# Group-normalised window attention with relative position bias and LoRA-merged qkv weights

A Trainium2 kernel in raw Bass, and a series of changes to it. Each change is traced through the code, then its result is given.

`prepare` merges the LoRA factors into the qkv weights, scales the weights and splits them into fp16 high and low parts. `attend` then works on pairs of images: each engine walks its own step list through `sequence`, where a step with offset `old` handles pair q - old in round q, so several pairs are in flight at once. Tensor computes the projections, relative-position terms, output transposes and group statistics into a ring of `BANKS` PSUM banks, each reused only after the `read` count of its previous user, and the scores and probability products into `score` and `o_ps`. Scalar makes the exponentials and most of the high halves, Vector the reductions, the low halves and head 1's high half of `split`, SP the DMA transposes, and Pool clears the padded buffers and takes the inverse deviation. Semaphores whose awaited counts grow with the pair and step number order these engines.

## The inputs

The reference program's inputs, by name, type and shape:

~~~text
x: float32 [64, 14, 14, 768]
L0_conv_qkv_w: float32 [2304, 768]
L0_conv_qkv_b: float32 [2304]
L0_conv_proj_w: float32 [768, 768]
L0_conv_proj_b: float32 [768]
L0_conv_la_q: float32 [4, 768]
L0_conv_lb_q: float32 [768, 4]
L0_conv_la_v: float32 [4, 768]
L0_conv_lb_v: float32 [768, 4]
L0_conv_rel_pos_h: float32 [27, 64]
L0_conv_rel_pos_w: float32 [27, 64]
~~~

## The kernel

This version passes the check below. Parts that the changes do not touch are left out, as marked.

~~~python
from contextlib import ExitStack
import concourse.bass as bass
from concourse import mybir
F32 = mybir.dt.float32
F16 = mybir.dt.float16
U32 = mybir.dt.uint32
ALU = mybir.AluOpType
ACT = mybir.ActivationFunctionType
AX = mybir.AxisListType
RMAX = bass.bass_isa.ReduceOp.max
B, H, W, C = 64, 14, 14, 768
NH, HD = 12, 64
LORA = 4
GROUPS = 32
EPS = 1e-5
PAIRS = B // 2
TOK = H * W
HALF = TOK // 2
ROWS = 112
KEYS = 128
BANKS = 5
NT = 2 * TOK
CT = C // 128
HP = NH // 2
GP = C // GROUPS
SW = H * 2 * HP
RC = 3
RCH = (H + RC - 1) // RC
YS = 2
HEADS_A = 5
REL_ONE = 4096.0
REL_EXP = float(8.0 / REL_ONE)
SCALE = HD ** -0.5
def each(kind, old, *ks):
    return [(kind, old, k) for k in ks]
PE_ORDER = (
# ... lines 37 to 47 left out
    + each("S", 0, 11) + each("P", 0, 9) + each("K", -1, 0) + each("Y", 1, 5) + each("Z", 1, 4))
def soft(u):
    return each("N", 0, u) + each("T", 0, u)
ACT_ORDER = (
    each("Y", 2, 5) + each("U", -1, 1) + soft(0) + each("V", 0, 0)
    + each("K", 0, 1) + each("P", 1, 11) + soft(1) + each("V", 0, 1)
    + each("Y", 1, 0) + each("I", -1, 0) + each("N", 0, 2) + each("K", 0, 2) + each("T", 0, 2) + each("I", -1, 1)
    + each("Y", 1, 1) + each("P", 0, 1) + soft(3) + each("Y", 1, 2)
    + each("V", 0, 2) + soft(4) + each("K", 0, 3)
    + each("Q", -1, 0) + each("P", 0, 3) + soft(5) + each("V", 0, 3) + each("LD", -2, 0)
    + each("Q", -1, 1) + each("N", 0, 6) + each("K", 0, 4) + each("T", 0, 6)
    + each("Q", -1, 2) + each("P", 0, 5) + soft(7) + each("V", 0, 4)
    + each("Q", -1, 3) + soft(8) + each("Q", -1, 4)
    + each("Q", -1, 5) + each("P", 0, 7) + each("N", 0, 9) + each("K", 0, 5) + each("T", 0, 9) + each("R", -1, 0)
    + each("Y", 1, 3)
    + each("R", -1, 1, 2) + each("N", 0, 10) + each("R", -1, 3, 4) + each("T", 0, 10) + each("V", 0, 5)
    + each("Y", 1, 4) + each("U", -2, 0) + each("P", 0, 9) + each("N", 0, 11) + each("K", -1, 0) + each("T", 0, 11))
DVE_ORDER = (
    each("S", 0, 0) + each("D", -1, 1) + soft(0) + each("V", 0, 0) + each("Z", 2, 4, 5)
    + each("S", 0, 1) + each("G", -1, 1) + each("K", 0, 1) + each("P", 1, 11) + each("E", -1, 0) + soft(1)
    + each("G", -1, 2) + each("V", 0, 1) + each("H", -1, 0)
    + each("S", 0, 2) + each("H", -1, 1) + each("N", 0, 2) + each("K", 0, 2) + each("T", 0, 2) + each("L", -1, 0)
    + each("S", 0, 3) + each("Z", 1, 0) + each("P", 0, 1) + each("L", -1, 1) + soft(3)
    + each("S", 0, 4) + each("V", 0, 2) + each("Z", 1, 1) + soft(4) + each("K", 0, 3)
    + each("S", 0, 5) + each("Z", 1, 2) + each("Q", -1, 0) + each("P", 0, 3) + soft(5) + each("V", 0, 3)
    + each("S", 0, 6) + each("Q", -1, 1) + each("N", 0, 6) + each("K", 0, 4) + each("T", 0, 6) + each("A", -2, 0)
    + each("S", 0, 7) + each("Q", -1, 2) + each("P", 0, 5) + soft(7) + each("V", 0, 4) + each("A", -2, 1)
    + each("S", 0, 8) + each("Q", -1, 3) + each("G", -2, 0) + soft(8) + each("Q", -1, 4) + each("B", -2, 0)
    + each("S", 0, 9) + each("Q", -1, 5) + each("P", 0, 7) + each("N", 0, 9) + each("K", 0, 5) + each("T", 0, 9)
    + each("R", -1, 0)
    + each("S", 0, 10) + each("R", -1, 1, 2) + each("N", 0, 10) + each("R", -1, 3, 4) + each("T", 0, 10) + each("V", 0, 5)
    + each("S", 0, 11) + each("Z", 1, 3) + each("P", 0, 9) + each("N", 0, 11) + each("K", -1, 0) + each("T", 0, 11)
    + each("B", -2, 1) + each("D", -2, 0))
POOL_ORDER = each("G", -1, 1)
SP_ORDER = (
# ... lines 83 to 94 left out
PER_PAIR = {"Q": 6, "K": 6, "V": 6, "R": RCH, "Y": 6, "Z": 6, "G": 3}
def sequence(order, pairs):
    return [(kind, q - old, k) for q in range(-2, pairs + 2) for kind, old, k in order if 0 <= q - old < pairs]
def ring_plan(pairs):
    users = [step for step in sequence(PE_ORDER, pairs) if step[0] in PER_PAIR]
    bank = {step: n % BANKS for n, step in enumerate(users)}
    user_before = {step: users[n - BANKS] for n, step in enumerate(users) if n >= BANKS}
    return bank, user_before
def wait(eng, sem, count):
    if count > 0:
        eng.wait_ge(sem, count)
def build(nc, x, qkv_w, qkv_b, proj_w, proj_b, la_q, lb_q, la_v, lb_v, rel_h, rel_w, out, pairs=PAIRS):
    V, A, T, G = nc.vector, nc.scalar, nc.tensor, nc.gpsimd
    with ExitStack() as keep:
        def sb(stack, name, shape, dt):
            return stack.enter_context(nc.sbuf_tensor(name, shape, dt))
# ... lines 111 to 126 left out
        x_in = keep.enter_context(nc.semaphore("x_in"))
# ... lines 128 to 131 left out
def prepare(nc, g):
# ... lines 133 to 135 left out
    NR = 2 * H - 1
    with ExitStack() as own:
# ... lines 138 to 151 left out
        ring = own.enter_context(nc.psum_tensor("prep_ring", [128, 4, 512], F32))
        lora_ps = own.enter_context(nc.psum_tensor("lora_ps", [128, 4, 512], F32))
        sem = lambda name: own.enter_context(nc.semaphore(name))
# ... lines 155 to 167 left out
        def _(sp):
            sp.dma_start(la[:, 0, :], g["la_q"]).then_inc(lora_in, 16)
            sp.dma_start(la[:, 1, :], g["la_v"]).then_inc(lora_in, 16)
            sp.dma_start(lb[:, 0], g["lb_q"].rearrange("(p j) r -> p j r", j=CT)).then_inc(lora_in, 16)
            sp.dma_start(lb[:, 1], g["lb_v"].rearrange("(p j) r -> p j r", j=CT)).then_inc(lora_in, 16)
            for i, src in ((0, g["qkv_w"][0:C]), (1, g["qkv_w"][C:2 * C]), (2, g["qkv_w"][2 * C:3 * C]),
                           (3, g["proj_w"])):
                sp.dma_start(stage[:, CT * i:CT * i + CT, :],
                             src.rearrange("(j p) c -> p j c", p=128)).then_inc(w_in[i], 16)
            sp.dma_start(g["x_sb"][:, :, :], g["x_rows"][0]).then_inc(g["x_in"], 16)
        @block.scalar
        def _(act):
            act.dma_start(bias[:, 0:18], g["qkv_b"].rearrange("(j p) -> p j", p=128),
                          allow_slow_non_contiguous=True).then_inc(small_in, 16)
            act.dma_start(bias[:, 18:24], g["proj_b"].rearrange("(j p) -> p j", p=128),
                          allow_slow_non_contiguous=True).then_inc(small_in, 16)
            for copy in range(2):
                act.dma_start(rel[:, 0, copy, :], g["rel_h"]).then_inc(small_in, 16)
                act.dma_start(rel[:, 1, copy, :], g["rel_w"]).then_inc(small_in, 16)
            act.wait_ge(scaled, 1)
            for n, (grp, t, j0) in enumerate(turns):
                act.wait_ge(turned, n + 1)
                A.activation(w_hi[:, t, 128 * j0:128 * j0 + 384], ring[:, n % 4, 0:384], ACT.Copy,
                             scale=inv[:, grp:grp + 1]).then_inc(hi_made, 1)
            act.wait_ge(rel_ps_done, 1)
            for ax in range(2):
                A.activation(rel16[:, 0, ax, :], lora_ps[:, ax, 0:TOK], ACT.Copy,
                             scale=inv[:, 4:5]).then_inc(rel_hi_made, 1)
        @block.gpsimd
        def _(pool):
            count = [0]
            def step(ins):
                count[0] += 1
                ins.then_inc(pool_step, 1)
                pool.wait_ge(pool_step, count[0])
            step(G.memset(ident[:, :], 0.0))
            step(G.affine_select(out=ident[:, :], in_=ident[:, :], compare_op=ALU.not_equal, fill=1.0, base=0,
                                 pattern=[[-1, 128]], channel_multiplier=1))
            step(G.memset(gmean[:, :], 1.0 / (GP * TOK)))
            step(G.memset(pick[:, :, :], 0.0))
            step(G.affine_select(out=pick[:, :, :], in_=pick[:, :, :], compare_op=ALU.not_equal, fill=1.0,
                                 base=1 - H, pattern=[[-1, H], [1, H]], channel_multiplier=1))
            step(G.memset(onehot[:, :], 0.0))
            for quad in range(4):
                view = onehot[:, :].rearrange("p (h w) -> p h w", h=H)
                pattern = [[-1, H], [0, W]] if quad % 2 == 0 else [[0, H], [-1, W]]
                for part in range(2):
                    step(G.affine_select(out=view, in_=view, compare_op=ALU.not_equal, fill=REL_ONE,
                                         base=-(32 * quad + 16 * part), pattern=pattern, channel_multiplier=1))
            step(G.memset(mask[:, :], 0.0))
            for at in range(16, 128, 16):
                step(G.affine_select(out=mask[:, :], in_=mask[:, :], compare_op=ALU.is_ge,
                                     fill=float(at // 16 % 2), base=at - 1, pattern=[[0, 1]],
                                     channel_multiplier=-1))
            G.memset(mx[:, :], 0.0).then_inc(consts_made, 1)
            pool.wait_ge(maxima, 1)
            G.partition_all_reduce(top[:, :], mx[:, :], 128, RMAX).then_inc(reduced, 1)
        @block.vector
        def _(dve):
            count = [0]
            def step(ins):
                count[0] += 1
                ins.then_inc(dve_step, 1)
                dve.wait_ge(dve_step, count[0])
# ... lines 232 to 235 left out
            def maximum(i):
                V.tensor_reduce(mx[:, i:i + 1], stage[:, CT * i:CT * i + CT, :], AX.XY, ALU.max,
                                apply_absolute_value=True)
# ... lines 239 to 266 left out
            step(V.tensor_tensor(mx[:, 0:3], mx[:, 0:3], bmx[:, 0:3], ALU.max))
            V.tensor_scalar(mx[:, :], mx[:, :], 1e-30, None, ALU.max).then_inc(maxima, 1)
            dve.wait_ge(reduced, 1)
            step(V.tensor_tensor(pw[:, :].bitcast(U32), top[:, :].bitcast(U32), expo[:, :], ALU.bitwise_and))
# ... lines 271 to 282 left out
            for n, (grp, t, j0) in enumerate(turns):
                dve.wait_ge(hi_made, n + 1)
                V.scalar_tensor_tensor(w_lo[:, t, 128 * j0:128 * j0 + 384], ring[:, n % 4, 0:384],
                                       inv[:, grp:grp + 1], w_hi[:, t, 128 * j0:128 * j0 + 384],
                                       ALU.mult, ALU.subtract).then_inc(lo_made, 1)
            for ax in range(2):
                dve.wait_ge(rel_hi_made, ax + 1)
                V.scalar_tensor_tensor(rel16[:, 1, ax, :], lora_ps[:, ax, 0:TOK], inv[:, 4:5],
                                       rel16[:, 0, ax, :], ALU.mult, ALU.subtract).then_inc(rel_lo_made, 1)
            dve.wait_ge(rel_lo_made, 2)
            for part, table in enumerate((rt_hi, rt_lo)):
# ... lines 294 to 298 left out
        @block.tensor
        def _(pe):
            pe.wait_ge(lora_in, 16 * 4)
            pe.wait_ge(pool_step, 2)
            for which in range(2):
                for j in range(CT):
                    last = T.transpose(ring[0:LORA, 2 * which + j // 4, 128 * (j % 4):128 * (j % 4) + 128],
                                       lb[:, which, j, :], ident[:, :])
            last.then_inc(lb_turned, 1)
            pe.wait_ge(lbT_made, 4)
            for n, j in enumerate(lora_tiles):
                if n >= 2:
                    pe.wait_ge(merged, n - 1)
                which, jj = n // CT, n % CT
                for half in range(2):
                    last = T.matmul(lora_ps[:, 2 * (n % 2) + half, 0:384],
                                    lbT[:, which, 128 * jj:128 * jj + 128],
                                    la[:, which, 384 * half:384 * half + 384], start=True, stop=True)
                last.then_inc(lora_done, 1)
            pe.wait_ge(merged, 12)
            pe.wait_ge(small_in, 16 * 6)
            pe.wait_ge(pool_step, 5)
            for ax in range(2):
                last = T.matmul(lora_ps[:, ax, 0:TOK], rel[:, ax, :, :].rearrange("r c d -> r (c d)"),
                                pick[:, :, :].rearrange("r a b -> r (a b)"), start=True, stop=True)
            last.then_inc(rel_ps_done, 1)
            pe.wait_ge(w_in[1], 16)
            pe.wait_ge(w_in[3], 16)
            for n, (grp, t, j0) in enumerate(turns):
                if n >= 4:
                    pe.wait_ge(lo_made, n - 3)
                for i in range(3):
                    last = T.transpose(ring[:, n % 4, 128 * i:128 * i + 128],
                                       stage[:, j0 + i, 128 * t:128 * t + 128], ident[:, :])
                last.then_inc(turned, 1)
def attend(nc, g, pairs):
# ... lines 335 to 342 left out
    with ExitStack() as own:
        S = lambda name, shape, dt: sb(own, name, shape, dt)
        sem = lambda name: own.enter_context(nc.semaphore(name))
# ... lines 346 to 351 left out
        qw_hi, qw_lo = columns[:, 0], columns[:, 1]
        squares = xs[0:HALF].rearrange("p a b c -> p (a b c)").bitcast(F32).rearrange("p (b c) -> p b c", b=4)
        k_hi = S("k_hi", [128, 2, NT], F16)
        k_lo = S("k_lo", [128, 2, NT], F16)
        rel_sb = S("rel_sb", [128, HP, NT], F16)
        rel_q = S("rel_q", [128, HP, NT], F16)
        rel_part = S("rel_part", [128, 2, RC * SW], F16)
        v_split = S("v_split", [128, 2, 2, 4, KEYS], F16)
        v_tok = S("v_tok", [128, 2, 2, 4, 128], F16)
        prob = S("prob", [HALF, 2, 2, TOK], F32)
        split = S("split", [ROWS, 2, 2, 2, 2, 2, KEYS], F16)
        turned = S("turned", [128, 2, 2, 2, 2, 2, ROWS], F16)
        o_hi = S("o_hi", [128, 2, HP, NT], F16)
        o_lo = S("o_lo", [128, 2, HP, NT], F16)
# ... lines 366 to 369 left out
        row_sum = S("row_sum", [HALF, 2, 4], F32)
        row_inv = S("row_inv", [HALF, 2, 4], F32)
        sums = S("sums", [HALF, 2, GROUPS], F32)
        mean = S("mean", [HALF, 2, GROUPS], F32)
# ... lines 374 to 377 left out
        diagonal = S("diagonal", [2 * GROUPS, 2 * GROUPS], F32)
        ones = S("ones", [2 * GROUPS, HALF], F32)
        ring = own.enter_context(nc.psum_tensor("ring", [128, BANKS, 512], F32))
        score = own.enter_context(nc.psum_tensor("score", [128, 2, 512], F32))
        o_ps = own.enter_context(nc.psum_tensor("o_ps", [128, 512], F32))
        y_in = [sem(f"y_in{i}") for i in range(YS)]
        y_out = [sem(f"y_out{i}") for i in range(YS)]
        rel_copied_a, rel_copied_b = sem("rel_copied_a"), sem("rel_copied_b")
        done = {k: sem(f"done_{k}") for k in PER_PAIR}
        read = {k: sem(f"read_{k}") for k in PER_PAIR}
        hi_made = {k: sem(f"hi_made_{k}") for k in ("Q", "K", "V", "R")}
        scores_done, neg_max_made, exps_done = sem("scores_done"), sem("neg_max_made"), sem("exps_done")
        head0_hi_made, head1_hi_made, split_made = sem("head0_hi_made"), sem("head1_hi_made"), sem("split_made")
        xs_zeroed, v_zeroed, split_zeroed, ones_made = sem("xs_zeroed"), sem("v_zeroed"), sem("split_zeroed"), sem("ones_made")
        sp_go = sem("sp_go")
        v_in = [sem("v_in0"), sem("v_in1")]
        turned_in = [sem("turned_in0"), sem("turned_in1")]
        pv_done, o_hi_made, o_lo_made = sem("pv_done"), sem("o_hi_made"), sem("o_lo_made")
        row_max_made, row_inv_made = sem("row_max_made"), sem("row_inv_made")
        minus_half_made = sem("minus_half_made")
        summed, centred, squared = sem("summed"), sem("centred"), sem("squared")
        inv_dev_made, diagonal_made = sem("inv_dev_made"), sem("diagonal_made")
        normed, xs_hi_made, xs_lo_made, xn_in = sem("normed"), sem("xs_hi_made"), sem("xs_lo_made"), sem("xn_in")
        bank_of, user_before = ring_plan(pairs)
        block = own.enter_context(nc.Block())
        @block.sync
        def _(sp):
            def copy_rel(heads, copied):
                for head in range(2):
                    for ax in range(2):
                        at = 64 * head + 32 * ax
                        sp.dma_start(rel_q[at:at + 32, heads],
                                     rel_sb[64 * ax + 32 * head:64 * ax + 32 * head + 32, heads]).then_inc(copied, 16)
            for kind, p, k in sequence(SP_ORDER, pairs):
                if kind == "CA":
                    wait(sp, read["R"], RCH * p + RCH)
                    wait(sp, scores_done, 12 * (p - 1) + 2 * HEADS_A)
                    copy_rel(slice(0, HEADS_A), rel_copied_a)
                elif kind == "CB":
                    wait(sp, read["R"], RCH * p + RCH)
                    wait(sp, scores_done, 12 * p)
                    copy_rel(slice(HEADS_A, HP), rel_copied_b)
                elif kind == "VT":
                    wait(sp, read["V"], 6 * p + k + 1)
                    sp.sem_inc(sp_go, 1)
                    if 12 * p + 2 * k - 2 > 0:
                        wait(sp, pv_done, 12 * p + 2 * k - 2)
                        sp.sem_inc(sp_go, 1)
                    sp.dma_start_transpose(v_tok[:, k % 2].rearrange("p a b d -> p (a b) d"),
                                           v_split[:, k % 2].rearrange("d a b k -> d (a b k)")).then_inc(v_in[k % 2], 16)
                elif kind == "T":
                    wait(sp, split_made, 12 * p + k + 1)
                    sp.sem_inc(sp_go, 1)
                    sp.dma_start_transpose(turned[:, k % 2].rearrange("p a b c d r -> p (a b c d) r"),
                                           split[:, k % 2].rearrange("r a b c d k -> r (a b c d k)")
                                           ).then_inc(turned_in[k % 2], 16)
                elif kind == "XT":
                    part, image = k // 2, k % 2
                    wait(sp, xs_lo_made if part else xs_hi_made, 2 * p + image + 1)
                    sp.sem_inc(sp_go, 1)
                    sp.dma_start_transpose(xn[:, p % 2, part, 2 * image:2 * image + 2].rearrange("p b c r -> p (b c) r"),
                                           xs[0:ROWS, part, 2 * image:2 * image + 2].rearrange("r b c -> r (b c)")
                                           ).then_inc(xn_in, 16)
                elif kind == "ST":
                    wait(sp, read["Z"], 6 * p + k + 1)
                    sp.dma_start(out_rows[p][:, :, 128 * k:128 * k + 128], y_sb[:, k % YS]).then_inc(y_out[k % YS], 16)
                elif kind == "LY":
                    wait(sp, y_out[k % YS], 16 * (CT // YS) * p + 16 * (k // YS))
                    sp.dma_start(y_sb[:, k % YS], x_rows[p][:, :, 128 * k:128 * k + 128]).then_inc(y_in[k % YS], 16)
            for slot in range(YS):
                sp.wait_ge(y_out[slot], 16 * (CT // YS) * pairs)
        @block.tensor
        def _(pe):
            for step in sequence(PE_ORDER, pairs):
                kind, p, k = step
                par = p % 2
                if kind in PER_PAIR:
                    bank = bank_of[step]
                    if step in user_before:
                        before, p_before, k_before = user_before[step]
                        wait(pe, read[before], PER_PAIR[before] * p_before + k_before + 1)
                if kind in ("Q", "K", "V"):
                    j = CT * "QKV".index(kind) + k
                    for c in range(CT):
                        if kind == "Q" and k == 0 and c == 0:
                            wait(pe, xn_in, 64 * p + 64)
                        for part, (w, xx) in enumerate(((w_hi, 0), (w_hi, 1), (w_lo, 0))):
                            last = T.matmul(ring[:, bank, 0:NT], w[:, c, 128 * j:128 * j + 128],
# ... lines 466 to 468 left out
                elif kind == "R":
                    if k == 0:
                        wait(pe, read["Q"], 6 * p + 6)
                    T.matmul(ring[:, bank, 0:2], w_hi[:, 0, 0:128], w_hi[:, 0, 0:2], start=True, stop=True)
                    n_rows = min(RC, H - RC * k)
# ... lines 474 to 489 left out
                elif kind == "S":
                    hp, image = k // 2, k % 2
                    if k == 0:
                        wait(pe, rel_copied_a, 64 * p + 64)
                    if k == 2 * HEADS_A:
                        wait(pe, rel_copied_b, 64 * p + 64)
                    wait(pe, read["K"], 6 * p + hp + 1)
                    wait(pe, exps_done, 12 * p + k)
                    c0 = TOK * image
                    keys = slice(c0, c0 + TOK)
                    for half in range(2):
                        qs = slice(c0 + HALF * half, c0 + HALF * half + HALF)
                        to = slice(TOK * half, TOK * half + TOK)
                        for part, (stat, kk) in enumerate((
                                (q_hi[:, par, hp], k_hi[:, hp % 2, keys]), (q_lo[:, par, hp], k_hi[:, hp % 2, keys]),
                                (q_hi[:, par, hp], k_lo[:, hp % 2, keys]), (rel_q[:, hp], onehot))):
                            for head in range(2):
                                rows = slice(64 * head, 64 * head + 64)
                                last = T.matmul(score[0:HALF, head, to], stat[rows, qs], kk[rows, :],
                                                start=(part == 0), stop=(part == 3))
                    last.then_inc(scores_done, 1)
                elif kind == "P":
                    hp, image = k // 2, k % 2
                    wait(pe, turned_in[image], 96 * p + 16 * hp + 16)
                    wait(pe, v_in[hp % 2], 48 * p + 16 * (hp // 2) + 16)
                    if image == 0:
                        wait(pe, o_lo_made, 6 * p + hp)
                    c0 = TOK * image
                    for kh in range(2):
                        for part, (vv, pp) in enumerate(((0, 0), (0, 1), (1, 0))):
                            for head in range(2):
                                rows = slice(64 * head, 64 * head + 64)
                                last = T.matmul(o_ps[rows, c0:c0 + TOK], v_tok[0:HALF, hp % 2, vv, 2 * image + kh, rows],
                                                turned[0:HALF, image, pp, head, :, kh, 0:HALF],
                                                start=(kh == 0 and part == 0), stop=(kh == 1 and part == 2))
                    last.then_inc(pv_done, 1)
                elif kind == "Y":
                    if k == 0:
                        wait(pe, o_lo_made, 6 * p + 6)
                    j = 3 * CT + k
                    for c in range(HP):
                        for part, (w, oo) in enumerate(((w_hi, o_hi), (w_hi, o_lo), (w_lo, o_hi))):
                            last = T.matmul(ring[:, bank, 0:NT], w[:, c, 128 * j:128 * j + 128], oo[:, par, c, :],
                                            start=(c == 0 and part == 0), stop=(c == HP - 1 and part == 2))
                    last.then_inc(done[kind], 1)
                elif kind == "Z":
                    wait(pe, read["Y"], 6 * p + k + 1)
                    for i in range(4):
                        last = T.transpose(ring[0:HALF, bank, 128 * i:128 * i + 128],
                                           yT[:, HALF * i:HALF * i + HALF], ident[:, :])
                    last.then_inc(done[kind], 1)
                elif kind == "G":
                    if k < 2:
                        wait(pe, summed, 4 * p + 2 * k + 2)
                    else:
                        if p == 0:
                            pe.wait_ge(ones_made, 1)
                        wait(pe, diagonal_made, p + 1)
                    both = sums[:, :, :].rearrange("p n g -> p (n g)")
                    if k == 0:
                        last = T.matmul(ring[0:HALF, bank, 0:2 * GROUPS], gmean[:, :], both, start=True, stop=True)
                    elif k == 1:
                        last = T.matmul(ring[0:2 * GROUPS, bank, 0:1], both, gmean[:, 0:1], start=True, stop=True)
                    else:
                        last = T.matmul(ring[0:HALF, bank, 0:2 * GROUPS], ones[:, :], diagonal[:, :], start=True, stop=True)
                    last.then_inc(done[kind], 1)
        @block.scalar
        def _(act):
            for step in sequence(ACT_ORDER, pairs):
# ... lines 559 to 561 left out
                if kind == "LD":
                    if p > 0:
                        wait(act, xs_lo_made, 2 * p)
                        act.dma_start(x_sb[:, :, :], x_rows[p]).then_inc(x_in, 16)
                elif kind in ("Q", "K"):
                    wait(act, done[kind], 6 * p + k + 1)
                    j = CT * "QK".index(kind) + k
                    to = q_hi[:, par, k, :] if kind == "Q" else k_hi[:, k % 2, :]
                    last = A.activation(to, ring[:, bank, 0:NT], ACT.Identity, bias=bias[:, j:j + 1])
                    if kind == "Q":
                        by_column = ring[:, bank, 0:NT].rearrange("p (a w) -> p w a", w=W)
                        last = A.activation(qw_hi[:, k], by_column, ACT.Identity, bias=bias[:, j:j + 1])
                    last.then_inc(hi_made[kind], 1)
                elif kind == "V":
                    wait(act, done[kind], 6 * p + k + 1)
                    if p == 0 and k == 0:
                        act.wait_ge(v_zeroed, 1)
                    A.activation(v_split[:, k % 2, 0, :, 0:HALF],
                                 ring[:, bank, 0:NT].rearrange("p (a k) -> p a k", a=4),
                                 ACT.Copy).then_inc(hi_made[kind], 1)
                elif kind == "R":
                    wait(act, done[kind], RCH * p + k + 1)
                    wait(act, read["R"], RCH * p + k - 1)
                    n_rows = min(RC, H - RC * k)
                    n = SW * n_rows
                    A.activation(rel_part[0:64, k % 2, 0:n], ring[0:64, bank, 0:n], ACT.Copy,
                                 scale=rel_hi_scale[0:64, :])
                    A.activation(rel_part[64:128, k % 2, 0:n],
                                 ring[64:128, bank, 0:n].rearrange("p (i x) -> p x i", i=n_rows), ACT.Copy,
                                 scale=rel_hi_scale[64:128, :]).then_inc(hi_made[kind], 1)
                elif kind == "N":
                    wait(act, neg_max_made, 12 * p + k + 1)
                    for i in range(4):
                        head, half = i // 2, i % 2
                        last = A.activation(prob[:, head, half, :], score[0:HALF, head, TOK * half:TOK * half + TOK],
                                            ACT.Exp, bias=neg_max[:, k % 2, i:i + 1], scale=exp_scale[0:HALF, :],
                                            accum_out=row_sum[:, k % 2, i:i + 1])
                    last.then_inc(exps_done, 1)
                elif kind == "T":
                    wait(act, row_inv_made, 12 * p + k + 1)
                    if p == 0 and k == 0:
                        act.wait_ge(split_zeroed, 1)
                    wait(act, pv_done, 12 * p + k - 1)
                    for half in range(2):
                        last = A.activation(split[0:HALF, k % 2, 0, 0, half, :, 0:HALF],
                                            prob[:, 0, half, :].rearrange("p (a k) -> p a k", a=2),
                                            ACT.Copy, scale=row_inv[:, k % 2, half:half + 1])
                    last.then_inc(head0_hi_made, 1)
                elif kind == "P":
                    hp = k // 2
                    wait(act, pv_done, 12 * p + k + 1)
                    A.activation(o_hi[:, par, hp, :], o_ps[:, 0:NT], ACT.Identity,
                                 bias=bias[:, 2 * CT + hp:2 * CT + hp + 1]).then_inc(o_hi_made, 1)
                elif kind == "Y":
                    wait(act, done[kind], 6 * p + k + 1)
                    wait(act, done["Z"], 6 * p + k)
                    A.activation(yT[:, :], ring[:, bank, 0:NT], ACT.Identity,
                                 bias=bias[:, 3 * CT + k:3 * CT + k + 1],
                                 scale=y_scale[:, :]).then_inc(read["Y"], 1)
                elif kind == "U":
                    wait(act, centred, 2 * p + k + 1)
                    if p == 0 and k == 0:
                        act.wait_ge(xs_zeroed, 1)
                    wait(act, done["R"], RCH * p)
                    two = slice(2 * k, 2 * k + 2)
                    A.activation(squares[:, two], x_sb[:, two, :], ACT.Square).then_inc(squared, 1)
                elif kind == "I":
                    wait(act, normed, 2 * p + k + 1)
                    two = slice(2 * k, 2 * k + 2)
                    A.activation(xs[0:HALF, 0, two], x_sb[:, two, :], ACT.Copy).then_inc(xs_hi_made, 1)
        @block.gpsimd
        def _(pool):
            G.memset(minus_half[:, :], -0.5).then_inc(minus_half_made, 1)
            G.memset(ones[:, :], 1.0).then_inc(ones_made, 1)
            G.memset(xs[:, :, :, :].rearrange("p a b c -> p (a b c)"), 0.0).then_inc(xs_zeroed, 1)
            G.memset(v_split[:, :, :, :, :].rearrange("p s a b k -> p (s a b k)"), 0.0).then_inc(v_zeroed, 1)
            G.memset(split[:, :, :, :, :, :, :].rearrange("r s a b c d k -> r (s a b c d k)"), 0.0).then_inc(split_zeroed, 1)
            pool.wait_ge(minus_half_made, 1)
            for kind, p, k in sequence(POOL_ORDER, pairs):
                wait(pool, read["G"], 3 * p + 2)
                G.tensor_tensor(inv_dev[:, :], var_eps[:, :], minus_half[:, :], ALU.pow).then_inc(inv_dev_made, 1)
        @block.vector
        def _(dve):
            for step in sequence(DVE_ORDER, pairs):
                kind, p, k = step
                par = p % 2
                bank = bank_of[step] if kind in PER_PAIR else 0
                if kind in ("Q", "K"):
                    wait(dve, hi_made[kind], 6 * p + k + 1)
                    j = CT * "QK".index(kind) + k
                    hi, lo = ((q_hi[:, par, k, :], q_lo[:, par, k, :]) if kind == "Q"
                              else (k_hi[:, k % 2, :], k_lo[:, k % 2, :]))
                    last = V.scalar_tensor_tensor(lo, ring[:, bank, 0:NT], bias[:, j:j + 1], hi, ALU.add, ALU.subtract)
                    if kind == "Q":
                        by_column = ring[:, bank, 0:NT].rearrange("p (a w) -> p w a", w=W)
                        last = V.scalar_tensor_tensor(qw_lo[:, k], by_column, bias[:, j:j + 1], qw_hi[:, k],
                                                      ALU.add, ALU.subtract)
                    last.then_inc(read[kind], 1)
                elif kind == "V":
                    wait(dve, hi_made[kind], 6 * p + k + 1)
                    V.tensor_tensor(v_split[:, k % 2, 1, :, 0:HALF],
                                    ring[:, bank, 0:NT].rearrange("p (a k) -> p a k", a=4),
                                    v_split[:, k % 2, 0, :, 0:HALF], ALU.subtract).then_inc(read[kind], 1)
                elif kind == "R":
                    if k == 0:
# ... lines 667 to 673 left out
                    V.scalar_tensor_tensor(to.rearrange("p g i w -> p g (i w)"),
                                           ring[0:64, bank, 0:n].rearrange("p (g w) -> p g w", w=wide),
                                           rel_scale[0:64, :],
                                           rel_part[0:64, k % 2, 0:n].rearrange("p (g w) -> p g w", w=wide),
                                           ALU.mult, ALU.subtract)
                    to = rel_sb[64:128, :, :].rearrange("p a (b h w) -> p (a b h) w", b=2, h=H)[:, :, lines]
                    last = V.scalar_tensor_tensor(to, ring[64:128, bank, 0:n].rearrange("p (i x) -> p x i", i=n_rows),
                                                  rel_scale[64:128, :],
                                                  rel_part[64:128, k % 2, 0:n].rearrange("p (x i) -> p x i", i=n_rows),
                                                  ALU.mult, ALU.subtract)
                    last.then_inc(read[kind], 1)
                elif kind == "S":
                    wait(dve, scores_done, 12 * p + k + 1)
                    V.tensor_reduce(row_max[:, k % 2, :],
                                    score[0:HALF, :, 0:2 * TOK].rearrange("p a (b k) -> p a b k", b=2),
                                    AX.X, ALU.max).then_inc(row_max_made, 1)
                    wait(dve, row_max_made, 12 * p + k + 1)
                    V.tensor_scalar(neg_max[:, k % 2, :], row_max[:, k % 2, :], neg_scale[0:HALF, :], None,
                                    ALU.mult).then_inc(neg_max_made, 1)
                elif kind == "N":
                    wait(dve, exps_done, 12 * p + k + 1)
                    V.reciprocal(row_inv[:, k % 2, :], row_sum[:, k % 2, :]).then_inc(row_inv_made, 1)
                    wait(dve, row_inv_made, 12 * p + k + 1)
                    if p == 0 and k == 0:
                        dve.wait_ge(split_zeroed, 1)
                    wait(dve, turned_in[k % 2], 96 * p + 16 * (k // 2))
                    for half in range(2):
                        last = V.tensor_scalar(split[0:HALF, k % 2, 0, 1, half, :, 0:HALF],
                                               prob[:, 1, half, :].rearrange("p (a k) -> p a k", a=2),
                                               row_inv[:, k % 2, 2 + half:3 + half], None, ALU.mult)
                    last.then_inc(head1_hi_made, 1)
                elif kind == "T":
                    for head in (1, 0):
                        wait(dve, head1_hi_made if head else head0_hi_made, 12 * p + k + 1)
                        for half in range(2):
                            last = V.scalar_tensor_tensor(
                                split[0:HALF, k % 2, 1, head, half, :, 0:HALF],
                                prob[:, head, half, :].rearrange("p (a k) -> p a k", a=2),
                                row_inv[:, k % 2, 2 * head + half:2 * head + half + 1],
                                split[0:HALF, k % 2, 0, head, half, :, 0:HALF], ALU.mult, ALU.subtract)
                    last.then_inc(split_made, 1)
                elif kind == "P":
                    hp = k // 2
                    wait(dve, o_hi_made, 6 * p + hp + 1)
                    V.scalar_tensor_tensor(o_lo[:, par, hp, :], o_ps[:, 0:NT], bias[:, 2 * CT + hp:2 * CT + hp + 1],
# ... lines 719 to 730 left out
                elif kind == "D":
                    wait(dve, squared, 2 * p + k + 1)
                    two = slice(2 * k, 2 * k + 2)
                    V.tensor_reduce(sums[:, k, :], squares[:, two].rearrange("p b (g c) -> p g b c", c=GP),
                                    AX.XY, ALU.add).then_inc(summed, 1)
                elif kind == "G" and k == 1:
                    wait(dve, done["G"], 3 * p + 2)
                    V.tensor_scalar(var_eps[:, :], ring[0:2 * GROUPS, bank, 0:1], EPS, None,
                                    ALU.add).then_inc(read["G"], 1)
                elif kind == "E":
                    wait(dve, inv_dev_made, p + 1)
                    V.tensor_scalar(diagonal[:, :], ident[0:2 * GROUPS, 0:2 * GROUPS], inv_dev[:, :], None,
                                    ALU.mult).then_inc(diagonal_made, 1)
                elif kind == "G":
                    wait(dve, done["G"], 3 * p + k + 1)
# ... lines 746 to 760 left out
_INS = ["x", "L0_conv_qkv_w", "L0_conv_qkv_b", "L0_conv_proj_w", "L0_conv_proj_b", "L0_conv_la_q",
        "L0_conv_lb_q", "L0_conv_la_v", "L0_conv_lb_v", "L0_conv_rel_pos_h", "L0_conv_rel_pos_w"]
def kernel(**inputs):
# ... lines 764 to 768 left out
    for name in _INS:
        a = np.ascontiguousarray(inputs[name])
        arrays[f"in_{name}"] = a
        args.append(nc.dram_tensor(f"in_{name}", a.shape, mybir.dt.from_np(a.dtype), kind="ExternalInput").ap())
    args.append(nc.dram_tensor("out_0", (B, H, W, C), F32, kind="ExternalOutput").ap())
# ... lines 774 to 777 left out
~~~

## The check

Each version is built for the chip and then run in the instruction-level simulator with its race detector on. The run must end, and the outputs must be finite and agree with the reference within bounds. A version can fail by a data race (a PSUM bank conflict among them), a semaphore race, a deadlock, NaN or inf, wrong values, a read of memory that it has not written, or a refusal by the build. The simulator fills memory that was never written with NaN and refuses most reads of bytes that still belong to an earlier tile.

## Change 1, to the kernel above

~~~diff
--- before.py
+++ after.py
@@ -574,8 +574,6 @@
                     last.then_inc(hi_made[kind], 1)
                 elif kind == "V":
                     wait(act, done[kind], 6 * p + k + 1)
-                    if p == 0 and k == 0:
-                        act.wait_ge(v_zeroed, 1)
                     A.activation(v_split[:, k % 2, 0, :, 0:HALF],
                                  ring[:, bank, 0:NT].rearrange("p (a k) -> p a k", a=4),
                                  ACT.Copy).then_inc(hi_made[kind], 1)
@@ -602,11 +600,12 @@
                     if p == 0 and k == 0:
                         act.wait_ge(split_zeroed, 1)
                     wait(act, pv_done, 12 * p + k - 1)
-                    for half in range(2):
-                        last = A.activation(split[0:HALF, k % 2, 0, 0, half, :, 0:HALF],
-                                            prob[:, 0, half, :].rearrange("p (a k) -> p a k", a=2),
-                                            ACT.Copy, scale=row_inv[:, k % 2, half:half + 1])
-                    last.then_inc(head0_hi_made, 1)
+                    for head, made in enumerate((head0_hi_made, head1_hi_made)):
+                        for half in range(2):
+                            last = A.activation(split[0:HALF, k % 2, 0, head, half, :, 0:HALF],
+                                                prob[:, head, half, :].rearrange("p (a k) -> p a k", a=2),
+                                                ACT.Copy, scale=row_inv[:, k % 2, 2 * head + half:2 * head + half + 1])
+                        last.then_inc(made, 1)
                 elif kind == "P":
                     hp = k // 2
                     wait(act, pv_done, 12 * p + k + 1)
@@ -697,13 +696,8 @@
                     if p == 0 and k == 0:
                         dve.wait_ge(split_zeroed, 1)
                     wait(dve, turned_in[k % 2], 96 * p + 16 * (k // 2))
-                    for half in range(2):
-                        last = V.tensor_scalar(split[0:HALF, k % 2, 0, 1, half, :, 0:HALF],
-                                               prob[:, 1, half, :].rearrange("p (a k) -> p a k", a=2),
-                                               row_inv[:, k % 2, 2 + half:3 + half], None, ALU.mult)
-                    last.then_inc(head1_hi_made, 1)
                 elif kind == "T":
-                    for head in (1, 0):
+                    for head in (0, 1):
                         wait(dve, head1_hi_made if head else head0_hi_made, 12 * p + k + 1)
                         for half in range(2):
                             last = V.scalar_tensor_tensor(
~~~

The change drops Scalar's `v_zeroed` wait in the V step and moves the first-head-1 write of `split` from Vector's N step to Scalar's T step, with Vector's T loop taking head 0 first. Two things are to be checked: whether Pool's memset of `v_split` is ordered before Scalar's first write there, and whether Scalar's head 1 write of `split` follows the transpose that last read that slot.

Pool issues its memset of `v_split` ahead of the `G.tensor_tensor` that raises `inv_dev_made`. The Trainium skill (GPSIMD Engine Reference) says a Q7 core starts its next instruction once its share of the last is finished, and an instruction completes when all eight cores are done. `inv_dev_made` at 1 therefore covers the memset. Vector waits for it in E of pair 0, round q = -1, and first raises `neg_max_made` in S of round 0. Scalar's N with k = 0 waits for that count, and `soft(0)` precedes `each("V", 0, 0)`, so the first V write follows the memset.

Scalar's T keeps `wait(act, pv_done, 12 * p + k - 1)`, so P of step k - 2 is complete. That P waited for `turned_in[image]` at 96p + 16 * (k // 2), the full count of the transpose that last read slot k % 2. For k = 0 and 1 it is P 10 and 11 of the pair before, with 96p. Scalar still waits for `split_zeroed` first, and Vector's T waits for both heads before it raises `split_made`.

Verdict: it passes the check.

Result: the version passed the check.

## Change 2, to the kernel above

~~~diff
--- before.py
+++ after.py
@@ -542,8 +542,6 @@
                     if k < 2:
                         wait(pe, summed, 4 * p + 2 * k + 2)
                     else:
-                        if p == 0:
-                            pe.wait_ge(ones_made, 1)
                         wait(pe, diagonal_made, p + 1)
                     both = sums[:, :, :].rearrange("p n g -> p (n g)")
                     if k == 0:
~~~

The change removes Tensor's one-time wait on `ones_made` before the G matmul that reads `ones`, leaving the wait on `diagonal_made`. Two things are to be checked: whether Pool's memset of `ones` must be complete before its `tensor_tensor` increments `inv_dev_made`, and whether `diagonal_made` can reach the awaited count only after that increment.

`G.memset(ones[:, :], 1.0)` is the second instruction of Pool's block, and `G.tensor_tensor(inv_dev[:, :], ...)` comes after all five memsets. The Trainium skill (GPSIMD Engine Reference) says a Q7 core goes on to the next instruction only when its share of the current one is finished, and an instruction completes only when all eight cores are done, idle ones included. The first increment of `inv_dev_made` is attached to the `tensor_tensor`, so every core has by then finished its share of `ones`.

Vector's E for pair 0 runs `wait(dve, inv_dev_made, p + 1)`, a count of 1, and then the `V.tensor_scalar` whose completion raises `diagonal_made` to 1. Tensor's G with k = 2 keeps `wait(pe, diagonal_made, p + 1)`, again 1 for pair 0, directly before the matmul that takes `ones[:, :]` and `diagonal[:, :]`. The order runs memset, `tensor_tensor`, E, matmul.

The removed line applied only to p == 0. In later pairs Tensor's stream has already passed that first wait, so `ones` is complete for them too.

Verdict: it passes the check.

Result: the version passed the check.

## Change 3, on top of change 1

~~~diff
--- before.py
+++ after.py
@@ -542,8 +542,6 @@
                     if k < 2:
                         wait(pe, summed, 4 * p + 2 * k + 2)
                     else:
-                        if p == 0:
-                            pe.wait_ge(ones_made, 1)
                         wait(pe, diagonal_made, p + 1)
                     both = sums[:, :, :].rearrange("p n g -> p (n g)")
                     if k == 0:
@@ -574,6 +572,8 @@
                     last.then_inc(hi_made[kind], 1)
                 elif kind == "V":
                     wait(act, done[kind], 6 * p + k + 1)
+                    if p == 0 and k == 0:
+                        act.wait_ge(v_zeroed, 1)
                     A.activation(v_split[:, k % 2, 0, :, 0:HALF],
                                  ring[:, bank, 0:NT].rearrange("p (a k) -> p a k", a=4),
                                  ACT.Copy).then_inc(hi_made[kind], 1)
@@ -619,8 +619,6 @@
                                  scale=y_scale[:, :]).then_inc(read["Y"], 1)
                 elif kind == "U":
                     wait(act, centred, 2 * p + k + 1)
-                    if p == 0 and k == 0:
-                        act.wait_ge(xs_zeroed, 1)
                     wait(act, done["R"], RCH * p)
                     two = slice(2 * k, 2 * k + 2)
                     A.activation(squares[:, two], x_sb[:, two, :], ACT.Square).then_inc(squared, 1)
~~~

The change restores Scalar's `v_zeroed` wait in the V step and removes two others: Tensor's wait on `ones_made` in the G step and Scalar's wait on `xs_zeroed` in the U step. Two things are to be checked: whether the memset of `ones` is ordered before the matmul reading it through `diagonal_made`, and whether the memset of `xs` is ordered before Scalar's first write of `squares`.

`G.memset(ones[:, :], 1.0)` stands ahead of Pool's `G.tensor_tensor`, whose completion raises `inv_dev_made`. Each Q7 core takes the two in order, and the second completes only when all eight cores are done. Vector's E waits for `inv_dev_made` at 1 before it raises `diagonal_made`, and Tensor's G with k = 2 still waits for `diagonal_made` at 1. The matmul follows the memset of `ones`.

`squares` is a float32 view of `xs[0:HALF]`, 98 partitions that Pool's memset of `xs` also writes. Scalar's first write there is U with k = 0 of pair 0, in round q = -2. Its wait on `done["R"]` asks for 0 and is skipped, which leaves `centred` at 1.

Pool's other signals come too late to help. Vector meets `inv_dev_made` in E, round -1, behind D with k = 0, and that D waits for the `squared` which this very U raises. The waits on `v_zeroed` and `split_zeroed` stand in round 0. The two writes are unordered, and a memset landing second zeroes the squares that D sums.

Verdict: it fails with a data race.

Result: the version failed with a data race.

~~~text
RaceCondition: Single-core race (core 0)
WRITE(xs) without proper synchronization with prior op WRITE(xs) which is Pool instruction #33, but this WRITE is only synchronized with Pool instructions through #30.
Prior Instruction I-46292 :  PL Memset out=[dt.float16@xs_set:[[6144, 128], [1, 6144]]] mode=Const constant=0  update:S[xs_zeroed]++1
Current Instruction I-38744 : ACT Activation wait:S[centred]>=1 out=[dt.float32@xs_set:[[3072, 98], [1, 1536]]] in=[dt.float32@x_sb_set:[[3072, 98], [1, 1536]], 0, 1, 0] func=ActivationFunctionType.Square  update:S[squared]++1
~~~

## Change 4, to the kernel above

~~~diff
--- before.py
+++ after.py
@@ -63,7 +63,7 @@
     + each("R", -1, 1, 2) + each("N", 0, 10) + each("R", -1, 3, 4) + each("T", 0, 10) + each("V", 0, 5)
     + each("Y", 1, 4) + each("U", -2, 0) + each("P", 0, 9) + each("N", 0, 11) + each("K", -1, 0) + each("T", 0, 11))
 DVE_ORDER = (
-    each("S", 0, 0) + each("D", -1, 1) + soft(0) + each("V", 0, 0) + each("Z", 2, 4, 5)
+    each("S", 0, 0) + each("Z", 2, 4) + soft(0) + each("V", 0, 0) + each("Z", 2, 5) + each("D", -1, 1)
     + each("S", 0, 1) + each("G", -1, 1) + each("K", 0, 1) + each("P", 1, 11) + each("E", -1, 0) + soft(1)
     + each("G", -1, 2) + each("V", 0, 1) + each("H", -1, 0)
     + each("S", 0, 2) + each("H", -1, 1) + each("N", 0, 2) + each("K", 0, 2) + each("T", 0, 2) + each("L", -1, 0)
@@ -599,8 +599,6 @@
                     last.then_inc(exps_done, 1)
                 elif kind == "T":
                     wait(act, row_inv_made, 12 * p + k + 1)
-                    if p == 0 and k == 0:
-                        act.wait_ge(split_zeroed, 1)
                     wait(act, pv_done, 12 * p + k - 1)
                     for half in range(2):
                         last = A.activation(split[0:HALF, k % 2, 0, 0, half, :, 0:HALF],
@@ -620,8 +618,6 @@
                                  scale=y_scale[:, :]).then_inc(read["Y"], 1)
                 elif kind == "U":
                     wait(act, centred, 2 * p + k + 1)
-                    if p == 0 and k == 0:
-                        act.wait_ge(xs_zeroed, 1)
                     wait(act, done["R"], RCH * p)
                     two = slice(2 * k, 2 * k + 2)
                     A.activation(squares[:, two], x_sb[:, two, :], ACT.Square).then_inc(squared, 1)
~~~

The change moves Vector's D step for image 1 behind the first V step and splits the two Z steps, and removes Scalar's waits on `split_zeroed` in T and `xs_zeroed` in U. Two things are to be checked: whether the memset of `split` is ordered before Scalar's first write there, and whether the memset of `xs` is ordered before Scalar's first write of `squares`.

Scalar's first T waits for `row_inv_made` at 1. Vector raises it in N with k = 0 by the reciprocal, which stands before N's own `dve.wait_ge(split_zeroed, 1)`, so that line orders nothing here. E does: in round q = -1 Vector waited for `inv_dev_made`, from Pool's `tensor_tensor` behind the memset of `split`. By the Trainium skill (GPSIMD Engine Reference) each core finishes its share before the next instruction, and completion takes all eight cores. N runs in round 0, so the memset of `split` is ordered.

Pool's memset of `xs` covers the whole buffer, and `squares` views its first 98 partitions. Scalar's U with k = 0 of pair 0 runs in round -2. With `xs_zeroed` gone, `done["R"]` is awaited at 0, which `wait` skips, and only `centred` at 1 remains. Vector reaches E's wait on Pool after D with k = 0, and that D needs `squared` from this U. The moved D has k = 1 and comes after that D, in round -1.

The memset and the Square write touch the same bytes with no order between them.

Verdict: it fails with a data race.

Result: the version failed with a data race.

~~~text
RaceCondition: Single-core race (core 0)
WRITE(xs) without proper synchronization with prior op WRITE(xs) which is Pool instruction #33, but this WRITE is only synchronized with Pool instructions through #30.
Prior Instruction I-45524 :  PL Memset out=[dt.float16@xs_set:[[6144, 128], [1, 6144]]] mode=Const constant=0  update:S[xs_zeroed]++1
Current Instruction I-38745 : ACT Activation wait:S[centred]>=1 out=[dt.float32@xs_set:[[3072, 98], [1, 1536]]] in=[dt.float32@x_sb_set:[[3072, 98], [1, 1536]], 0, 1, 0] func=ActivationFunctionType.Square  update:S[squared]++1
~~~
